# Second convolution's sum of squares: work divided between the scalar and vector engines, with new completion counts

A Trainium2 kernel in raw Bass, reviewed for correctness before it was run.

## The reference

~~~python
import numpy as np
import jax
import jax.numpy as jnp
def _softmax(x, axis=-1):
    return jax.nn.softmax(x, axis=axis)
def _gelu(x):
    return jax.nn.gelu(x, approximate=True)
def _silu(x):
    return jax.nn.silu(x)
def _sigmoid(x):
    return jax.nn.sigmoid(x)
def _layernorm(x, axis=-1, eps=1e-5):
    m = jnp.mean(x, axis=axis, keepdims=True)
    v = jnp.var(x, axis=axis, keepdims=True)
    return (x - m) / jnp.sqrt(v + eps)
def _scatter_add(tgt, idx, src, axis=0):
    return tgt.at[idx].add(src)
def _segment_sum(src, seg, n):
    return jax.ops.segment_sum(src, seg, n)
kernel_name = 'mk_conv_preact_d4_conv_nchw16_449c52'
def setup_inputs(seed: int = 0):
    np.random.seed(seed)
    _w = jnp.asarray
    def _rec_inputs():
        import jax
        import jax.numpy as jnp
        _gk = jax.random.key(seed)
        x = -0.000125 + 0.9999 * jax.random.normal(jax.random.fold_in(_gk, 1), (8, 16, 512, 512), jnp.float32)
        return x
    x = _rec_inputs()
    def _L0_conv_setup():
        import jax, jax.numpy as jnp
        import numpy as np
        from jax import lax
        K = 3
        P = 1
        _CONV_PAD = K - 1 - P
        def _rconv(a, w):
            return lax.conv_general_dilated(a, w, window_strides=(1, 1), padding=[(_CONV_PAD, _CONV_PAD), (_CONV_PAD, _CONV_PAD)], dimension_numbers=('NCHW', 'OIHW', 'NCHW'))
        key = jax.random.key(seed)
        k1, k2, k3, k4, k5 = jax.random.split(key, 5)
        N, C_IN, C_OUT, H, W = (8, 16, 16, 512, 512)
        x = jax.random.normal(k1, (N, C_IN, H, W), dtype=jnp.float32)
        scale = 1.0 / np.sqrt(C_IN * K * K)
        w_real = jax.random.normal(k2, (C_IN, C_OUT, K, K), dtype=jnp.float32) * scale
        w_imag = jax.random.normal(k3, (C_IN, C_OUT, K, K), dtype=jnp.float32) * scale
        b_real = jax.random.normal(k4, (C_OUT,), dtype=jnp.float32) * scale
        b_imag = jax.random.normal(k5, (C_OUT,), dtype=jnp.float32) * scale
        return {'x': x, 'w_real': w_real, 'w_imag': w_imag, 'b_real': b_real, 'b_imag': b_imag}
    _L0_conv_all = _L0_conv_setup()
    _L0_conv_in = {k: v for k, v in _L0_conv_all.items() if k in ('w_real', 'w_imag', 'b_real', 'b_imag', )}
    del _L0_conv_all
    def _L1_conv_setup():
        import jax, jax.numpy as jnp
        import numpy as np
        key = jax.random.key(seed)
        uvs = jax.random.normal(key, (16, 16, 512, 256), dtype=jnp.float32)
        return {'uvs': uvs}
    _L1_conv_all = _L1_conv_setup()
    _L1_conv_in = {k: v for k, v in _L1_conv_all.items() if k in ()}
    del _L1_conv_all
    def _L2_conv_setup():
        import jax, jax.numpy as jnp
        import numpy as np
        B, CIN, COUT, H, W_ = (8, 16, 16, 1024, 1024)
        KH = KW = 3
        PH = PW = 1
        key = jax.random.key(seed)
        kx, kw = jax.random.split(key)
        x = jax.random.normal(kx, (B, CIN, H, W_), dtype=jnp.float32)
        Wt = jax.random.normal(kw, (COUT, CIN, KH, KW), dtype=jnp.float32) * 0.1
        return {'x': x, 'W': Wt}
    _L2_conv_all = _L2_conv_setup()
    _L2_conv_in = {k: v for k, v in _L2_conv_all.items() if k in ('W', )}
    del _L2_conv_all
    def _L3_conv_setup():
        import jax, jax.numpy as jnp
        import numpy as np
        from jax import lax
        C_OUT, C_IN, KH, KW = (16, 16, 3, 3)
        STRIDE = (1, 1)
        PADDING = ((1, 1), (1, 1))
        DILATION = (1, 1)
        key = jax.random.key(seed)
        kx, kw = jax.random.split(key)
        x = jax.random.normal(kx, (8, C_IN, 512, 512), dtype=jnp.float32)
        weight = jax.random.normal(kw, (C_OUT, C_IN * KH * KW), dtype=jnp.float32) * 0.1
        return {'x': x, 'weight': weight}
    _L3_conv_all = _L3_conv_setup()
    _L3_conv_in = {k: v for k, v in _L3_conv_all.items() if k in ('weight', )}
    del _L3_conv_all
    return {
        "x": x,
        "L0_conv_w_real": _L0_conv_in["w_real"],
        "L0_conv_w_imag": _L0_conv_in["w_imag"],
        "L0_conv_b_real": _L0_conv_in["b_real"],
        "L0_conv_b_imag": _L0_conv_in["b_imag"],
        "L2_conv_W": _L2_conv_in["W"],
        "L3_conv_weight": _L3_conv_in["weight"],
    }
def reference(x, L0_conv_w_real, L0_conv_w_imag, L0_conv_b_real, L0_conv_b_imag, L2_conv_W, L3_conv_weight):
    import jax
    import jax.numpy as jnp
    def _L0_conv_ref(x, w_real, w_imag, b_real, b_imag):
        import jax, jax.numpy as jnp
        import numpy as np
        from jax import lax
        K = 3
        P = 1
        _CONV_PAD = K - 1 - P
        def _rconv(a, w):
            return lax.conv_general_dilated(a, w, window_strides=(1, 1), padding=[(_CONV_PAD, _CONV_PAD), (_CONV_PAD, _CONV_PAD)], dimension_numbers=('NCHW', 'OIHW', 'NCHW'))
        X = jnp.fft.rfftn(x, axes=(-2, -1), norm='backward')
        Xr, Xi = (jnp.real(X), jnp.imag(X))
        wr = jnp.transpose(jnp.flip(w_real, axis=(-2, -1)), (1, 0, 2, 3))
        wi = jnp.transpose(jnp.flip(w_imag, axis=(-2, -1)), (1, 0, 2, 3))
        Yr = _rconv(Xr, wr) - _rconv(Xi, wi) + b_real[:, None, None]
        Yi = _rconv(Xr, wi) + _rconv(Xi, wr) + b_imag[:, None, None]
        Y = lax.complex(Yr, Yi)
        return jnp.fft.irfftn(Y, axes=(-2, -1), norm='backward')
    def _L1_conv_ref(uvs):
        import jax, jax.numpy as jnp
        import numpy as np
        u, v = jnp.split(uvs, 2, axis=1)
        left_gate = jax.nn.relu(jnp.sign(jnp.einsum('bkmd,bkd->bkm', u, v.sum(axis=2))))[..., None]
        right_gate = jax.nn.relu(jnp.sign(jnp.einsum('bknd,bkd->bkn', v, u.sum(axis=2))))[..., None]
        return jnp.concatenate([left_gate * u, right_gate * v], axis=1)
    def _L2_conv_ref(x, W):
        import jax, jax.numpy as jnp
        import numpy as np
        B, CIN, COUT, H, W_ = (8, 16, 16, 1024, 1024)
        KH = KW = 3
        PH = PW = 1
        return jax.lax.conv_general_dilated(x, W, window_strides=(1, 1), padding=((PH, PH), (PW, PW)), dimension_numbers=('NCHW', 'OIHW', 'NCHW'))
    def _L3_conv_ref(x, weight):
        import jax, jax.numpy as jnp
        import numpy as np
        from jax import lax
        C_OUT, C_IN, KH, KW = (16, 16, 3, 3)
        STRIDE = (1, 1)
        PADDING = ((1, 1), (1, 1))
        DILATION = (1, 1)
        w = weight.reshape(C_OUT, C_IN, KH, KW)
        out = lax.conv_general_dilated(x, w, window_strides=STRIDE, padding=PADDING, rhs_dilation=DILATION, dimension_numbers=('NCHW', 'OIHW', 'NCHW'), feature_group_count=1)
        return out
    def _gn(v, G=8, eps=1e-5):
        B_, C_, H_, W_ = v.shape
        g = v.reshape(B_, G, C_ // G, H_, W_)
        m = jnp.mean(g, axis=(2, 3, 4), keepdims=True)
        s = jnp.var(g, axis=(2, 3, 4), keepdims=True)
        return ((g - m) / jnp.sqrt(s + eps)).reshape(v.shape)
    def _ln_c(v, eps=1e-6):
        m = jnp.mean(v, axis=1, keepdims=True)
        s = jnp.var(v, axis=1, keepdims=True)
        return (v - m) / jnp.sqrt(s + eps)
    def _ln_t(v, eps=1e-5):
        m = jnp.mean(v, axis=-1, keepdims=True)
        s = jnp.var(v, axis=-1, keepdims=True)
        return (v - m) / jnp.sqrt(s + eps)
    def _to_tokens(v):
        B_, C_, H_, W_ = v.shape
        return v.reshape(B_, C_, H_ * W_).transpose(0, 2, 1)
    def _from_tokens(t, like):
        B_, C_, H_, W_ = like.shape
        return t.transpose(0, 2, 1).reshape(B_, C_, H_, W_)
    x = x + _L0_conv_ref(_gn(x), L0_conv_w_real, L0_conv_w_imag, L0_conv_b_real, L0_conv_b_imag)
    x = x + _L1_conv_ref(_gn(x))
    x = x + _L2_conv_ref(_gn(x), L2_conv_W)
    x = x + _L3_conv_ref(_gn(x), L3_conv_weight)
    return x
_drawn_inputs = setup_inputs
def setup_inputs(seed=0):
    import zlib
    import numpy as np
    out = dict(_drawn_inputs(seed))
    spreads = {}
    factors = {'L0_conv_b_real': 200.0, 'L0_conv_b_imag': 200.0}
    for name, (base, spread) in spreads.items():
        noise = np.random.default_rng([zlib.crc32(name.encode()), seed]).standard_normal(out[name].shape)
        drawn = base * np.exp(spread * noise) if base else spread * noise
        out[name] = jnp.asarray(drawn.astype(out[name].dtype))
    for name, factor in factors.items():
        out[name] = (out[name] * factor).astype(out[name].dtype)
    return out
~~~

## The kernel before

This version passed the check below.

Parts that the change does not touch are left out, as marked.

~~~python
from contextlib import ExitStack
import numpy as np
import concourse.bass as bass
from concourse import mybir
F32 = mybir.dt.float32
ALU = mybir.AluOpType
ACT = mybir.ActivationFunctionType
AX_X = mybir.AxisListType.X
B, C, N = 8, 16, 512
P = 128
HP = P // 2
ROWS = 8
STRIPS = N // ROWS
UNROLL = 4
TILES = 4
TM = P // TILES
EPS = 1e-5
HALF = N // 2
NG = 24
HW_ = HALF + NG
TAPS = 3
GROUP = 4
GROUPS = STRIPS // GROUP
SLOTS3 = 2 * GROUP
STORES = 16 * GROUPS // 2
WIDE = N + 2
PAIRS = STRIPS // 2
DEPTH = 4
LAG = TAPS + 1
CONVOLVED = 1 + 2 * PAIRS
EVICTED = 1 + 2 * STRIPS
GATES_AHEAD = 3 * GROUP
PREPARING = (8, 16)
DOT_CREDIT = 2
FREE = 1
MIXED_CREDIT = 2
AHEAD = 3
H_CREDIT = 8
T_CREDIT = 2
TABLES = 8
KINDS = 7
A_CREDIT = 4
AXB, AXC, AXS = 0, 1, 2
ZR = 96
# ... lines 45 to 156 left out
DVE_B = 6
MOMENTS = 5
Z_STEPS = 36
DVE_PREPS = 91
def program(nc, x, t_eye, t_hil, t_fix, t_trig, t_strip, t_rows, t_gsel, t_zsel, t_fold, t_partner, t_eye_mix,
            t_eye_conv, t_small, t_bias, w_mix, w_u, w_bias, w_conv, out):
    with ExitStack() as ctx:
        def sb(name, *shape):
            return ctx.enter_context(nc.sbuf_tensor(name, list(shape), F32))
        def sem(name):
            return ctx.enter_context(nc.semaphore(name))
        ps = ctx.enter_context(nc.psum_tensor("ps", [P, 8, 512], F32))
        BU = (0, 1, 7)
        BT, BH, BE, BZ = 0, 1, 6, 7
        BY, BV, BX = 0, 4, 6
        stat = ps[:, BE, 16:32]
        BTAIL = 7
# ... lines 174 to 195 left out
        SHARED = 2 * UNROLL * N + UNROLL * N + 2 * N + N + UNROLL * 2 * 3 * TM + TABLES * (P + HP)
# ... lines 197 to 212 left out
        cout = shared[:, 0:SLOTS3 * N].rearrange("p (k w) -> p k w", w=N)
        junk = part("p (q w) -> p (q w)", q=2, w=HALF)
        wst = part("p (k v a m) -> p k v a m", k=UNROLL, v=2, a=3, m=TM)
        strip = part("p (k w) -> p k w", k=TABLES, w=P + HP)
# ... lines 217 to 220 left out
        work = sb("work", P, 3, N)
        vc, vs, vy = (work[:, k, :] for k in range(3))
        shifted = work[:].rearrange("p a w -> p (a w)")[:, 0:3 * KINDS * STRIPS].rearrange("p (j k s) -> p j k s", j=3, k=KINDS)
        sums = sb("sums", P, 2, STRIPS)
# ... lines 225 to 227 left out
        u = sb("u", P, N)
        cols = sb("cols", P, 8, STRIPS + 1)
        vec = sb("vec", P, 32)
        red = sb("red", P, GROUP)
        s_const = sem("constants_loaded")
        s_setup = sem("setup_steps")
        s_based = sem("setup_done")
        s_pool = sem("pool_zeroed")
        s_cols, s_sp, s_act = sem("tail_columns_zeroed"), sem("sp_slots_free"), sem("act_slots_free")
        s_dve, s_pad = sem("gates_may_start"), sem("pads_may_change")
        a_loaded = [sem(f"a_loaded{k}") for k in range(UNROLL)]
        a_table = [sem(f"a_table{k}") for k in range(UNROLL)]
        a_squared, a_projected = sem("a_squared"), sem("a_projected")
        z_steps = sem("z_steps")
        v_xsq = sem("x_squares")
        d_prep, v_var, a_root = sem("dve_prep_steps"), sem("var_ready"), sem("root_ready")
        a_kept, p_zt = sem("column_sums_kept"), sem("pe_zt")
        p_stat, p_zin, p_zh, p_u = sem("pe_stat"), sem("pe_zin"), sem("pe_zh"), sem("pe_u")
        v_sums0, v_zt, v_scaled, v_z, v_u = sem("sums0"), sem("zt_ready"), sem("mix_scaled"), sem("z_ready"), sem("u_ready")
        x_loaded = [sem(f"x_loaded{k}") for k in range(UNROLL)]
        tab_loaded = [sem(f"tab_loaded{k}") for k in range(TABLES)]
        turned, xt_ready, h_done = sem("turned"), sem("xt_ready"), sem("h_done")
        planes_ready, mixed, v_copied = sem("planes_ready"), sem("mixed"), sem("v_copied")
        f_ready, e_done = sem("edge_terms_ready"), sem("e_done")
        b_steps, y_evicted, y_squared = sem("b_steps"), sem("y_evicted"), sem("y_squared")
        v_zc, p_cols, a_cols = sem("column_planes"), sem("pe_column_sums"), sem("column_sums_of_y_kept")
        v_sums1, p_stat1, v_colv = sem("sums1"), sem("pe_stat1"), sem("colv_ready")
        dotted = sem("dotted")
        v_sums2, p_stat2, v_conv2 = sem("sums2"), sem("pe_stat2"), sem("conv2_weights")
        gated, v_gates = sem("gated"), sem("gates_ready")
        c_stored = [sem(f"out_stored{k}") for k in range(SLOTS3)]
        pads_zeroed, v_pads, pair_due, halved = sem("pads_zeroed"), sem("pads3_ready"), sem("conv_pair_due"), sem("conv_pair_halved")
        convolved, evicted, c_squared, c_reduced = sem("convolved"), sem("evicted"), sem("c_squared"), sem("c_reduced")
        v_sums3, p_stat3, v_conv3, p_bias3, v_bias3 = sem("sums3"), sem("pe_stat3"), sem("conv3_weights"), sem("pe_bias3"), sem("bias3")
        block = ctx.enter_context(nc.Block())
        MEAN, RS, NEGM, VAR, MZ, MEANP, SV, BIAS3, SVQ, EPS_Q, COLQ, KQ = 0, 1, 2, 3, 5, 6, 7, 9, 10, 26, 28, 30
        ST, ST1, CM, XSQ, ZSUM, ZV = 12, 14, 16, 17, 18, 20
        def v1(k, p0=0, p1=P):
            return vec[p0:p1, k:k + 1]
        assert STRIPS % UNROLL == 0 and UNROLL == GROUP == TILES
        G_OUT, G_Z, G_PART = (0, 128), (128, 128 + ZR), (128 + ZR, 256 + ZR)
        split_in = lambda a: a.rearrange("p (w q) -> p q w", q=2)
        halves = lambda a: a.rearrange("p (q w) -> p q w", q=2)
        def strip_of(s):
            return x1[:, bass.ds(s, 1), 1:1 + N].rearrange("p a w -> p (a w)")
        def banks2(n):
            return 2 * (n % DEPTH), 2 * (n % DEPTH) + 1
        def banks3(n):
            return banks2(n if n < PREPARING[0] or n >= PREPARING[1] else 1 + n % 2)
        def ev(i, n):
            return i * EVICTED + n + FREE
        @block.sync
        def _(sp):
            for dst, src in ((eye[:], t_eye), (hil[:], t_hil), (fix[:], t_fix), (trig[:], t_trig),
                             (gsel[:], t_gsel), (zsel[:], t_zsel), (fold[:], t_fold), (conv_w[:], w_conv), (conv_eye[:], t_eye_conv), (partner[:], t_partner),
                             (small[:], t_small), (bias_w[:], w_bias), (eye_mix[:], t_eye_mix), (row_trig[:], t_rows),
                             (x1f[:, 0:576], w_mix.rearrange("p a b c d -> p (a b c d)")),
# ... lines 285 to 287 left out
            def load_x(i, s, pair, k):
                sp.wait_ge(mixed, i * PAIRS + pair - 1 + MIXED_CREDIT)
                if type(s) is int:
                    sp.sem_inc(s_sp, 1)
                sp.dma_start(xin[:, k % UNROLL, :], x[i].rearrange("c (s r) w -> s r c w", r=ROWS)[s]).then_inc(x_loaded[k % UNROLL], 16)
            def load_table(i, s, pair, k):
# ... lines 294 to 300 left out
            for k in range(SLOTS3):
                sp.sem_inc(c_stored[k], FREE)
            def load_next(image, s, t, k):
                sp.wait_ge(a_squared, t + 1)
# ... lines 305 to 313 left out
            def image(i, more):
                def feed(pair, slot):
                    if more:
                        for e in range(2):
                            load_next(i + 1, pair * 2 + e, i * STRIPS + pair * 2 + e + STRIPS, (slot + e) % UNROLL)
                    if type(pair) is not int or pair + AHEAD < PAIRS:
                        load_pair(i, pair + AHEAD, (slot + 2 * AHEAD) % TABLES)
                for pair in range(1, AHEAD):
                    load_pair(i, pair, 2 * pair)
                with sp.Fori(0, PAIRS // UNROLL - 1) as j:
                    for k in range(UNROLL):
                        feed(j * UNROLL + k, 2 * k)
                for pair in range(PAIRS - UNROLL, PAIRS):
                    feed(pair, 2 * pair % TABLES)
                if more:
                    load_pair(i + 1, 0, 0)
                with sp.Fori(0, GROUPS // 2) as j:
                    for k in range(SLOTS3):
                        sp.wait_ge(evicted, ev(i, 1 + STRIPS + j * SLOTS3 + k + 1))
                        sp.dma_start(out[i].rearrange("c (s r) w -> s r c w", r=ROWS)[j * SLOTS3 + k], cout[:, k, :]).then_inc(c_stored[k], 16)
            with sp.Fori(0, B - 1) as i:
                image(i, True)
            image(B - 1, False)
            for k in range(SLOTS3):
                sp.wait_ge(c_stored[k], B * STORES + FREE)
        @block.gpsimd
        def _(pool):
            nc.gpsimd.memset(u[:], 0.0).then_inc(s_pool, 1)
            nc.gpsimd.memset(u_base[:], 0.0).then_inc(s_pool, 1)
            with pool.Fori(0, B) as i:
                pool.wait_ge(v_colv, i + 1)
                pool.sem_inc(s_pad, 1)
                nc.gpsimd.memset(x1[:, :, 0:WIDE:WIDE - 1], 0.0).then_inc(pads_zeroed, 1)
        @block.scalar
        def _(act):
            act.sem_inc(a_squared, A_CREDIT)
            act.sem_inc(evicted, FREE)
            act.sem_inc(y_squared, FREE)
            act.sem_inc(xt_ready, FREE)
            def square_next(s, t, loads, k):
                act.wait_ge(a_loaded[k], loads * 16)
                nc.scalar.activation(junk, xa[:, k, :], ACT.Square, accum_out=cols[:, 6, bass.ds(s, 1)]).then_inc(a_squared, 1)
            with act.Fori(0, STRIPS // UNROLL) as j:
                for k in range(UNROLL):
                    act.wait_ge(a_squared, j * UNROLL + k + A_CREDIT)
                    square_next(j * UNROLL + k, j * UNROLL + k, j + 1, k)
            def keep(n):
                act.wait_ge(a_projected, n * STRIPS + STRIPS + A_CREDIT)
                nc.scalar.activation(halves(zz[:]), split_in(ps[:, BZ, :]), ACT.Identity).then_inc(a_kept, 1)
            keep(0)
            def root(i, n, dst, p1=P):
                act.wait_ge(v_var, i * MOMENTS + n + 1)
                nc.scalar.activation(v1(dst + 1, 0, p1), v1(dst + 3, 0, p1), ACT.Sqrt).then_inc(a_root, 1)
            def keep_parts(n):
                act.wait_ge(p_cols, 3 * n + 1)
                nc.scalar.activation(vsb[0:ZR, 0, :], ps[0:ZR, BT, :], ACT.Identity).then_inc(a_cols, 1)
                nc.scalar.activation(vsb[0:ZR, 1, :], ps[0:ZR, BH, :], ACT.Identity).then_inc(a_cols, 1)
            def keep_turned(n):
                act.wait_ge(p_cols, 3 * n + 2)
                nc.scalar.activation(vt, ps[:, BZ, :].rearrange("p (a b) -> p a b", a=4), ACT.Identity).then_inc(a_cols, 1)
            def keep_sums(n):
                act.wait_ge(p_cols, 3 * n + 3)
                for q in range(2):
                    nc.scalar.activation(split_in(colv)[:, q, :], split_in(ps[:, BT, :])[:, q, :], ACT.Identity,
                                         accum_out=v1(COLQ + q)).then_inc(a_cols, 1)
            root(0, 0, 0)
            root(0, 1, ZV, ZR)
# ... lines 381 to 383 left out
            def image(i, more):
                act.wait_ge(v_scaled, i + 1)
                u0 = i * (STRIPS // UNROLL)
                t0 = i * STRIPS
                def turned_out(s, e):
# ... lines 389 to 393 left out
                def evict(s, e, bank):
                    act.wait_ge(h_done, t0 + s + 1 + H_CREDIT)
                    for q in range(2):
                        ins = nc.scalar.activation(split_in(strip_of(s))[:, q, :], split_in(ps[:, bank, :])[:, q, :], ACT.Identity, bias=v1(MEAN),
                                                   accum_out=sums[:, q, bass.ds(s, 1)])
                    ins.then_inc(y_evicted, 1)
                def squares(s, k, uses):
                    for e in range(2):
                        act.wait_ge(y_evicted, t0 + s + e + 1)
                        act.wait_ge(y_squared, t0 + s + e + FREE)
                        if e == 0:
                            act.wait_ge(a_squared, t0 + STRIPS + s + A_CREDIT if more else B * STRIPS + A_CREDIT)
                        nc.scalar.activation(junk, strip_of(s + e), ACT.Square, accum_out=cols[:, 1, bass.ds(s + e, 1)]).then_inc(y_squared, 1)
                    if more:
                        for e in range(2):
                            act.wait_ge(y_squared, t0 + s + 2 + FREE)
                            act.wait_ge(a_squared, t0 + STRIPS + s + e + A_CREDIT)
                            square_next(s + e, t0 + STRIPS + s + e, u0 + STRIPS // UNROLL + uses + 1, k + e)
                def step(t, odd, uses):
                    for e in range(2):
# ... lines 414 to 416 left out
                for e in range(2):
                    turned_out(e, e)
                with act.Fori(0, PAIRS // 2 - 1) as j:
                    step(j * 2 + 1, 1, j)
                    step(j * 2 + 2, 0, j)
                step(PAIRS - 1, 1, PAIRS // 2 - 1)
                for e in range(2):
                    evict(STRIPS - 2 + e, e, BY + 2 + e)
                squares(STRIPS - 2, 2, PAIRS // 2 - 1)
                if more:
                    keep(i + 1)
                act.wait_ge(y_squared, t0 + STRIPS + FREE)
                if more:
                    act.wait_ge(a_squared, t0 + 2 * STRIPS + A_CREDIT)
                root(i, 2, 0)
                root(i, 3, ZV)
                act.wait_ge(convolved, i * CONVOLVED + 1)
                nc.scalar.activation(tail[:], ps[0:C, BTAIL, :], ACT.Identity, bias=v1(MEANP, 0, C),
                                     accum_out=cols[0:C, 2, STRIPS:STRIPS + 1]).then_inc(evicted, 1)
                def evict2(n, banks):
                    for k in range(2):
                        s = STRIPS - 2 + k - n * 2
                        act.wait_ge(convolved, i * CONVOLVED + 1 + n + 1)
                        nc.scalar.activation(strip_of(s), ps[:, banks[k], :], ACT.Identity, bias=v1(MEANP),
                                             accum_out=cols[:, 2, bass.ds(s, 1)]).then_inc(evicted, 1)
                def evict3(n, banks, e, use):
                    for k in range(2):
                        o = e * 2 + k
                        act.wait_ge(convolved, i * CONVOLVED + 1 + PAIRS + n + 1)
                        act.wait_ge(c_stored[o], i * STORES + use * 16 + FREE)
                        for h in range(1 + k):
                            to, of = (slice(0, P), slice(0, P)) if k == 0 else (slice(HP * h, HP * h + HP), slice(HP - HP * h, P - HP * h))
                            ins = nc.scalar.activation(cout[to, o, :], ps[of, banks[k], :], ACT.Identity, bias=v1(BIAS3, to.start, to.stop))
                        ins.then_inc(evicted, 1)
                with act.Fori(0, PAIRS // DEPTH) as j:
                    for e in range(DEPTH):
                        evict2(j * DEPTH + e, banks2(e))
                root(i, 4, ZV)
                act.wait_ge(v_bias3, i + 1)
                with act.Fori(0, PREPARING[0] // DEPTH) as j:
                    for e in range(DEPTH):
                        evict3(j * DEPTH + e, banks2(e), e, j)
                for n in range(PREPARING[0], PREPARING[1]):
                    if more and n == PREPARING[0] + 4:
                        keep_parts(i + 1)
                    if more and n == PREPARING[0] + 6:
                        keep_turned(i + 1)
                        keep_sums(i + 1)
                    evict3(n, banks3(n), n % DEPTH, n // DEPTH)
                    if more and n == PREPARING[0] + 1:
                        root(i + 1, 0, 0)
                        root(i + 1, 1, ZV, ZR)
                with act.Fori(PREPARING[1] // DEPTH, PAIRS // DEPTH) as j:
                    for e in range(DEPTH):
                        evict3(j * DEPTH + e, banks2(e), e, j)
            with act.Fori(0, B - 1) as i:
                image(i, True)
            image(B - 1, False)
        @block.vector
        def _(dve):
            V = nc.vector
            dve.sem_inc(c_squared, 2)
            dve.sem_inc(dotted, DOT_CREDIT)
            V.memset(cols[:, 2:4, STRIPS:STRIPS + 1], 0.0).then_inc(s_cols, 1)
            dve.sem_inc(c_reduced, FREE)
            st = Steps(dve, s_setup, 0)
            dve.wait_ge(s_const, 17 * 16)
            dve.wait_ge(s_pool, 2)
            wm = x1f[:, 0:576].rearrange("p (a b c d) -> p a b c d", a=3, b=3, c=2)
            wu = x1f[0:ZR, 1536:1824].rearrange("p (a b c d) -> p a b c d", a=3, b=3, c=2)
            tmp = x1f[:, 4096:8192]
            q3 = tmp[:, 0:576].rearrange("p (j b c d) -> p j b c d", j=3, b=3, c=2)
            pm = tmp[:, 1152:1152 + 384].rearrange("p (j f c d) -> p j f c d", j=3, f=2, c=2)
            fl = lambda a: a.rearrange("p b c d -> p (b c d)")
            st.did(V.tensor_copy(fl(q3[:, 0]), fl(wm[:, 1])))
            st.did(V.tensor_tensor(fl(q3[:, 1]), fl(wm[:, 2]), fl(wm[:, 0]), ALU.add))
            st.then(V.tensor_tensor(fl(q3[:, 2]), fl(wm[:, 2]), fl(wm[:, 0]), ALU.subtract))
            for j in range(3):
                for f, op in enumerate((ALU.add, ALU.subtract)):
                    st.did(V.tensor_tensor(pm[:, j, f], q3[:, j, 2], q3[:, j, 0], op))
            st.settle()
            for j in range(3):
                re, im = ((1, 0), (1, 1)) if j < 2 else ((1, 1), (-1, 0))
                for kind in range(2):
                    for a in range(3):
                        which, sgn = ((re, 1), (im, -1))[kind] if a != AXC else ((im, 1), (re, 1))[kind]
                        src = q3[:, j, 1, which[1]] if a == AXS else pm[:, j, a, which[1]]
                        st.did(V.tensor_scalar(mix_base[:, j, kind, a, :], src, float(which[0] * sgn), None, ALU.mult))
            pu = tmp[0:ZR, 2048:2048 + 192].rearrange("p (k f c d) -> p k f c d", k=3, f=2, c=2)
# ... lines 506 to 539 left out
            def take_next(n):
                dve.wait_ge(a_squared, n * STRIPS + STRIPS + A_CREDIT)
                V.tensor_reduce(v1(XSQ), cols[:, 6, 0:STRIPS], AX_X, ALU.add).then_inc(v_xsq, 1)
            take_next(0)
            def prepare(n):
# ... lines 545 to 557 left out
                dve.wait_ge(v_scaled, n + 1)
                zs, zhs, zg = vc, vs, gt
                c.did(V.tensor_scalar(zs[0:ZR, :], ps[0:ZR, BT, :], v1(MZ, 0, ZR), v1(ZV + 1, 0, ZR), ALU.subtract, ALU.mult))
                for q in range(2):
# ... lines 562 to 591 left out
            def image(i, more):
# ... lines 593 to 595 left out
                def make_planes(b, s, k, loads, pair):
                    dve.wait_ge(x_loaded[k], loads * 16)
                    dve.wait_ge(mixed, i * PAIRS + pair - 1 + MIXED_CREDIT)
                    fg = lambda a: a.rearrange("p v a o -> p (v a o)")
                    halves_in = lambda a, q: split_in(a)[:, q, :]
# ... lines 601 to 611 left out
                def copy_v(s, e, pair):
                    dve.wait_ge(mixed, i * PAIRS + pair + 1 + MIXED_CREDIT)
                    dve.wait_ge(turned, t0 + s - 1 + T_CREDIT)
                    V.tensor_copy(vsb[:, e, :], ps[:, BV + e, :]).then_inc(v_copied, 1)
                def slots_stored(first, n):
                    for k in range(first, first + n):
                        dve.wait_ge(c_stored[k], i * STORES + FREE)
                        dve.sem_inc(s_dve, 1)
                u0 = i * (STRIPS // UNROLL)
                steps_of = lambda s: Steps(dve, b_steps, (t0 + s) * DVE_B)
                def dot(s, odd):
                    dve.wait_ge(y_evicted, t0 + s + 1)
                    dve.wait_ge(dotted, t0 + s - 1 + DOT_CREDIT)
                    V.scalar_tensor_tensor((vc, vy)[odd], strip_of(s), 1.0, colv, ALU.mult, ALU.mult,
                                           accum_out=cols[:, 2, bass.ds(s, 1)]).then_inc(dotted, 1)
                def dots(pair):
                    for e in range(2):
                        dot(pair * 2 + e, e)
                def step(pair, odd, uses, last=False, dotting=True):
                    for e in range(2):
                        if not last:
                            s, k = pair * 2 + 2 + e, 2 * (1 - odd) + e
                            b = steps_of(s)
                            make_planes(b, s, k, u0 + uses + 1, pair + 1)
                            assert b.n == DVE_B, b.n
                        if e == 0:
# ... lines 638 to 642 left out
                for k in range(2):
                    make_planes(steps_of(k), k, k, u0 + 1, 0)
                slots_stored(SLOTS3 // 2, SLOTS3 // 2)
                step(0, 0, 0, dotting=False)
                step(1, 1, 1, dotting=False)
                dve.wait_ge(a_cols, 5 * i + 5)
                dve.sem_inc(s_dve, 1)
                with dve.Fori(1, PAIRS // 2 - 1) as j:
                    step(j * 2, 0, j)
                    step(j * 2 + 1, 1, j + 1)
                step(PAIRS - 2, 0, PAIRS // 2 - 1)
                step(PAIRS - 1, 1, PAIRS // 2, last=True)
                dots(PAIRS - 2)
                dots(PAIRS - 1)
                dve.wait_ge(dotted, t0 + STRIPS + DOT_CREDIT)
                dve.wait_ge(b_steps, (t0 + STRIPS) * DVE_B)
# ... lines 659 to 675 left out
                dve.wait_ge(y_evicted, t0 + STRIPS)
                dve.wait_ge(y_squared, t0 + STRIPS + FREE)
                w1, w2 = (work[:, k, 0:2 * STRIPS].rearrange("p (q s) -> p q s", q=2) for k in range(2))
                c.did(V.scalar_tensor_tensor(w1, edge[:], float(HALF), sums[:], ALU.mult, ALU.add))
                c.then(V.scalar_tensor_tensor(w2, edge[:], float(HALF) / 2, sums[:], ALU.mult, ALU.add))
                c.did(V.tensor_tensor(cols[:, 0, 0:STRIPS], w1[:, 0, :], w1[:, 1, :], ALU.add))
                c.then(V.scalar_tensor_tensor(w2, w2, 2.0, edge[:], ALU.mult, ALU.mult))
                c.then(V.tensor_tensor(cols[:, 1, 0:STRIPS], cols[:, 1, 0:STRIPS], w2[:, 0, :], ALU.add))
                c.then(V.tensor_tensor(cols[:, 1, 0:STRIPS], cols[:, 1, 0:STRIPS], w2[:, 1, :], ALU.add))
                c.did(V.tensor_reduce(v1(ST1), cols[:, 0, 0:STRIPS], AX_X, ALU.add))
                V.tensor_reduce(v1(ST1 + 1), cols[:, 1, 0:STRIPS], AX_X, ALU.add).then_inc(v_sums1, 1)
                dve.wait_ge(p_stat1, i + 1)
                c.then(V.tensor_scalar(v1(MEANP), stat[:, 2:3], float(-N), None, ALU.mult))
# ... lines 689 to 695 left out
                c.settle()
                S, Q, D, GA, A_, B_, T1, T2 = (cols[:, k, 0:STRIPS] for k in range(8))
                c.then(V.tensor_tensor(v1(SV), v1(SVQ), v1(SVQ + 1), ALU.add))
                c.then(V.tensor_tensor(v1(SV), v1(SV), v1(0), ALU.mult))
# ... lines 700 to 715 left out
                V.tensor_reduce(v1(ST + 1), T2, AX_X, ALU.add).then_inc(v_sums2, 1)
                dve.wait_ge(p_stat2, i + 1)
                c.then(V.tensor_copy(v1(MEANP), stat[:, 0:1]))
                c.did(V.tensor_scalar(B_, B_, v1(MEANP), None, ALU.subtract))
                for q in range(2):
                    c.did(V.tensor_tensor(gate_b[:, q, :], A_, edge[:, q, :], ALU.mult))
                c.settle()
                c.did(V.tensor_tensor(gate_b[:, 0, :], gate_b[:, 0, :], B_, ALU.add))
                V.tensor_tensor(gate_b[:, 1, :], gate_b[:, 1, :], B_, ALU.add).then_inc(v_gates, 1)
                moments(i, c, 3, stat[:, 0:2], ZV)
                def conv_weights(layer, done):
                    flat_c = lambda a: a.rearrange("p k f o -> p (k f o)")
                    V.scalar_tensor_tensor(flat_c(conv_s[:]), flat_c(conv_w[:, layer]), v1(ZV + 1),
                                           flat_c(conv_eye[:, layer]), ALU.mult, ALU.add).then_inc(done, 1)
                conv_weights(0, v_conv2)
                dve.wait_ge(v_gates, i + 1)
                dve.sem_inc(s_dve, 1)
                def gate(k):
                    s = STRIPS - 1 - k
                    for q in range(2):
                        of = split_in(strip_of(s))[:, q, :]
                        ins = V.tensor_scalar(of, of, cols[:, 4, bass.ds(s, 1)], gate_b[:, q, bass.ds(s, 1)], ALU.mult, ALU.add)
                    ins.then_inc(gated, 1)
                def squares(j):
                    dve.wait_ge(c_reduced, u0 + j + FREE)
                    for k in range(GROUP):
                        s = j * -GROUP + (STRIPS - 2 - 2 * (k // 2) + k % 2)
                        n = i * STRIPS + j * GROUP + k
                        dve.wait_ge(evicted, ev(i, 1 + j * GROUP + k + 1))
                        dve.wait_ge(c_squared, n + 1)
                        V.scalar_tensor_tensor((vc, vs)[k % 2], strip_of(s), 1.0, strip_of(s), ALU.mult, ALU.mult,
                                               accum_out=red[:, k:k + 1]).then_inc(c_squared, 1)
                    dve.wait_ge(c_squared, i * STRIPS + j * GROUP + GROUP + 2)
                    V.tensor_copy(cols[:, 3, bass.ds(j * GROUP, GROUP)], red[:, 0:GROUP]).then_inc(c_reduced, 1)
                with dve.Fori(0, GATES_AHEAD) as k:
                    gate(k)
                with dve.Fori(0, GROUPS - GATES_AHEAD // GROUP) as j:
                    for k in range(GROUP):
                        gate(j * GROUP + GATES_AHEAD + k)
                    squares(j)
                for j in range(GROUPS - GATES_AHEAD // GROUP, GROUPS):
                    squares(j)
                dve.wait_ge(c_reduced, u0 + GROUPS + FREE)
                dve.wait_ge(c_squared, (i + 1) * STRIPS + 2)
                c.did(V.scalar_tensor_tensor(vc[0:C, :], tail[:], 1.0, tail[:], ALU.mult, ALU.mult, accum_out=cols[0:C, 3, STRIPS:STRIPS + 1]))
                c.did(V.memset(cols[0:C, 2, 0:1], 0.0))
                c.then(V.memset(cols[0:C, 3, STRIPS - 2:STRIPS - 1], 0.0))
                for q in (2, 3):
                    V.tensor_reduce(v1(ST + q - 2), cols[:, q, :], AX_X, ALU.add).then_inc(v_sums3, 1)
                dve.wait_ge(p_stat3, i + 1)
                c.then(V.tensor_copy(v1(CM), stat[:, 0:1]))
                flat_t = trig[:].rearrange("p a w -> p (a w)")
                c.did(V.tensor_scalar(x1[:, :, 0:WIDE:WIDE - 1], flat_t[:, 0:2 * STRIPS + 2].rearrange("p (s e) -> p s e", e=2), 0.0, v1(CM), ALU.mult, ALU.add))
                c.did(V.tensor_scalar(x1[0:C, 0, 1:1 + N], trig[0:C, 0, :], 0.0, v1(CM, 0, C), ALU.mult, ALU.add))
                c.then(V.tensor_scalar(x1[0:TM, STRIPS, 1:1 + N], trig[0:TM, 0, :], 0.0, v1(CM, 0, TM), ALU.mult, ALU.add))
                V.tensor_copy(x1[0:C, STRIPS, 1:1 + N], tail[:]).then_inc(v_pads, 1)
                moments(i, c, 4, stat[:, 0:2], ZV)
                conv_weights(1, v_conv3)
                dve.wait_ge(p_bias3, i + 1)
                V.scalar_tensor_tensor(v1(BIAS3), stat[:, 4:5], -1.0 / TILES, v1(CM), ALU.mult, ALU.add).then_inc(v_bias3, 1)
                assert c.n == DVE_PREPS, c.n
                if more:
                    prepare(i + 1)
            with dve.Fori(0, B - 1) as i:
                image(i, True)
            image(B - 1, False)
        @block.tensor
        def _(pe):
            pe.sem_inc(a_projected, A_CREDIT)
            pe.sem_inc(mixed, MIXED_CREDIT)
            pe.sem_inc(h_done, H_CREDIT)
            pe.sem_inc(turned, T_CREDIT)
            pe.wait_ge(s_const, 17 * 16)
            def chunk(k):
# ... lines 790 to 828 left out
            def prepare_u(n):
                pe.wait_ge(v_z, n + 1)
                for a in range(3):
                    pe.matmul(ps[0:48, BU[a], :], u_base[:, 2 * a, :], vc[0:ZR, :], start=True, stop=False)
                    pe.matmul(ps[0:48, BU[a], :], u_base[:, 2 * a + 1, :], vs[0:ZR, :], start=False, stop=True)
                for e, (k, g0) in enumerate(((0, 0), (1, 12), (2, 6), (3, 18))):
                    mm = pe.matmul(ps[0:48, BE, 0:6], u_base[:, k, :], gt[0:ZR, g0:g0 + 6], start=(e == 0), stop=(e == 3))
                mm.then_inc(p_u, 1)
            def column_parts(n):
                pe.wait_ge(v_u, n + 1)
                pe.sem_inc(pair_due, 1)
                pe.wait_ge(v_zc, 3 * n + 3)
                pe.sem_inc(pair_due, 1)
                for a in range(3):
                    for v in range(2):
# ... lines 844 to 866 left out
            def image(i, more):
# ... lines 868 to 894 left out
                def hilbert(s, e, odd):
                    pe.wait_ge(xt_ready, t0 + s + 1 + FREE)
                    for q in range(4):
                        mm = pe.matmul(split_in(ps[:, BY + 2 * odd + e, :])[:, int(q < 2), :], xt[:, e, q, :], hil[:, q, 0:HALF],
                                       start=False, stop=True, skip_group_check=True)
                    mm.then_inc(h_done, 1)
                def turn(s, e):
                    pe.wait_ge(v_copied, t0 + s + 1)
                    pe.wait_ge(xt_ready, t0 + s + FREE)
                    for q in range(4):
                        mm = pe.transpose(ps[:, BX, q * P:(q + 1) * P], chunk(q)(vsb[:, e, :]), eye[:])
                    mm.then_inc(turned, 1)
                def project_next(k, table, uses, first):
                    if more:
                        for slot in (k, k + 1):
                            pe.wait_ge(a_loaded[slot], (u0 + STRIPS // UNROLL + uses + 1) * 16)
                        project(k, table, first)
                def step(t, odd, uses, table, table_uses, first=False):
# ... lines 913 to 919 left out
                pe.wait_ge(a_cols, 5 * i + 5)
                pe.wait_ge(evicted, ev(i, 0))
                mix(0, 0)
                for e in range(2):
# ... lines 924 to 953 left out
                def taps(n, p, banks, outputs, second, kw, done=None):
# ... lines 955 to 962 left out
                    if kw == TAPS - 1:
                        mm.then_inc((halved, convolved)[second], 1)
                def outputs2(s):
                    at, before = 2 * (s % 2), (s - 1, (TILES - 1 + 2 * ((s - 1) % 2)) % TILES) if s else None
# ... lines 967 to 975 left out
                for kw in range(TAPS):
                    mm = pe.matmul(ps[0:TM, BTAIL, :], conv_s[TM:2 * TM, kw, 0, :], x1[TM:2 * TM, STRIPS - 1, kw:kw + N], start=(kw == 0), stop=(kw == TAPS - 1))
                mm.then_inc(convolved, 1)
                for slot in range(PAIRS * TAPS + LAG):
                    n, kw = slot // TAPS, slot % TAPS
                    if n < PAIRS:
                        if kw == 0:
                            pe.wait_ge(gated, i * STRIPS + min(STRIPS, 2 * n + 3))
                            due()
                            if n >= DEPTH - 1:
                                pe.wait_ge(evicted, ev(i, 1 + 2 * (n - DEPTH + 1)))
                                due()
                        taps(n, PAIRS - 1 - n, banks2(n), outputs2, 0, kw)
                    n, kw = (slot - LAG) // TAPS, (slot - LAG) % TAPS
                    if n >= 0:
                        if kw == 0:
                            pe.wait_ge(halved, i * (2 * PAIRS) + n + 1)
                            due()
                        taps(n, PAIRS - 1 - n, banks2(n), outputs2, 1, kw)
# ... lines 995 to 1005 left out
                def first3(n, kw):
                    if kw == 0:
# ... lines 1008 to 1011 left out
                        if before:
                            pe.wait_ge(evicted, ev(i, 1 + STRIPS + 2 * before[-1] + 2))
                            due()
                    taps(n, n, banks3(n), outputs3, 0, kw)
                def second3(n, kw):
                    if kw == 0:
                        pe.wait_ge(halved, i * (2 * PAIRS) + PAIRS + n + 1)
                        due()
                    taps(n, n, banks3(n), outputs3, 1, kw)
# ... lines 1021 to 1027 left out
                for n in range(*PREPARING, 2):
# ... lines 1029 to 1032 left out
                    if more and n == PREPARING[0]:
                        pe.wait_ge(evicted, ev(i, 1 + STRIPS + 2 * n))
                        due()
                        prepare_z(i + 1)
# ... lines 1037 to 1057 left out
def kernel(x, L0_conv_w_real, L0_conv_w_imag, L0_conv_b_real, L0_conv_b_imag, L2_conv_W, L3_conv_weight):
# ... lines 1059 to 1067 left out
    args = {n: nc.dram_tensor(n, v.shape, _mybir.dt.from_np(v.dtype), kind="ExternalInput").ap() for n, v in arrays.items()}
    args["out"] = nc.dram_tensor("out", (B, C, N, N), _mybir.dt.float32, kind="ExternalOutput").ap()
# ... lines 1070 to 1073 left out
~~~

## The change

The squares of the second convolution's output, needed for the last group norm, were all taken on the vector engine and passed through a small staging tile. The change gives the odd strip of each pair to the scalar engine, which squares it with `ACT.Square` right after evicting it. The vector engine keeps the even strip and accumulates straight into `cols[:, 3, ...]`. A new semaphore `a_squared2` replaces `c_reduced`, and `c_squared` now counts one square per pair, so the vector engine carries less work while the convolution runs.

~~~diff
--- before.py
+++ after.py
@@ -256,9 +256,9 @@
         v_sums2, p_stat2, v_conv2 = sem("sums2"), sem("pe_stat2"), sem("conv2_weights")
         gated, v_gates = sem("gated"), sem("gates_ready")
         c_stored = [sem(f"out_stored{k}") for k in range(SLOTS3)]
         pads_zeroed, v_pads, pair_due, halved = sem("pads_zeroed"), sem("pads3_ready"), sem("conv_pair_due"), sem("conv_pair_halved")
-        convolved, evicted, c_squared, c_reduced = sem("convolved"), sem("evicted"), sem("c_squared"), sem("c_reduced")
+        convolved, evicted, c_squared, a_squared2 = sem("convolved"), sem("evicted"), sem("c_squared"), sem("squared_by_act")
         v_sums3, p_stat3, v_conv3, p_bias3, v_bias3 = sem("sums3"), sem("pe_stat3"), sem("conv3_weights"), sem("pe_bias3"), sem("bias3")
         block = ctx.enter_context(nc.Block())
         MEAN, RS, NEGM, VAR, MZ, MEANP, SV, BIAS3, SVQ, EPS_Q, COLQ, KQ = 0, 1, 2, 3, 5, 6, 7, 9, 10, 26, 28, 30
         ST, ST1, CM, XSQ, ZSUM, ZV = 12, 14, 16, 17, 18, 20
@@ -347,8 +347,9 @@
         @block.scalar
         def _(act):
             act.sem_inc(a_squared, A_CREDIT)
             act.sem_inc(evicted, FREE)
+            act.sem_inc(a_squared2, FREE)
             act.sem_inc(y_squared, FREE)
             act.sem_inc(xt_ready, FREE)
             def square_next(s, t, loads, k):
                 act.wait_ge(a_loaded[k], loads * 16)
@@ -438,8 +439,12 @@
                         s = STRIPS - 2 + k - n * 2
                         act.wait_ge(convolved, i * CONVOLVED + 1 + n + 1)
                         nc.scalar.activation(strip_of(s), ps[:, banks[k], :], ACT.Identity, bias=v1(MEANP),
                                              accum_out=cols[:, 2, bass.ds(s, 1)]).then_inc(evicted, 1)
+                    s = STRIPS - 1 - n * 2
+                    act.wait_ge(evicted, ev(i, 1 + n * 2 + 2))
+                    act.wait_ge(a_squared2, i * PAIRS + n + FREE)
+                    nc.scalar.activation(junk, strip_of(s), ACT.Square, accum_out=cols[:, 3, bass.ds(n * 2 + 1, 1)]).then_inc(a_squared2, 1)
                 def evict3(n, banks, e, use):
                     for k in range(2):
                         o = e * 2 + k
                         act.wait_ge(convolved, i * CONVOLVED + 1 + PAIRS + n + 1)
@@ -477,9 +482,8 @@
             V = nc.vector
             dve.sem_inc(c_squared, 2)
             dve.sem_inc(dotted, DOT_CREDIT)
             V.memset(cols[:, 2:4, STRIPS:STRIPS + 1], 0.0).then_inc(s_cols, 1)
-            dve.sem_inc(c_reduced, FREE)
             st = Steps(dve, s_setup, 0)
             dve.wait_ge(s_const, 17 * 16)
             dve.wait_ge(s_pool, 2)
             wm = x1f[:, 0:576].rearrange("p (a b c d) -> p a b c d", a=3, b=3, c=2)
@@ -736,28 +740,25 @@
                         of = split_in(strip_of(s))[:, q, :]
                         ins = V.tensor_scalar(of, of, cols[:, 4, bass.ds(s, 1)], gate_b[:, q, bass.ds(s, 1)], ALU.mult, ALU.add)
                     ins.then_inc(gated, 1)
                 def squares(j):
-                    dve.wait_ge(c_reduced, u0 + j + FREE)
-                    for k in range(GROUP):
-                        s = j * -GROUP + (STRIPS - 2 - 2 * (k // 2) + k % 2)
-                        n = i * STRIPS + j * GROUP + k
-                        dve.wait_ge(evicted, ev(i, 1 + j * GROUP + k + 1))
+                    for e in range(GROUP // 2):
+                        s = j * -GROUP + (STRIPS - 2 - 2 * e)
+                        n = i * PAIRS + j * (GROUP // 2) + e
+                        dve.wait_ge(evicted, ev(i, 1 + j * GROUP + 2 * e + 1))
                         dve.wait_ge(c_squared, n + 1)
-                        V.scalar_tensor_tensor((vc, vs)[k % 2], strip_of(s), 1.0, strip_of(s), ALU.mult, ALU.mult,
-                                               accum_out=red[:, k:k + 1]).then_inc(c_squared, 1)
-                    dve.wait_ge(c_squared, i * STRIPS + j * GROUP + GROUP + 2)
-                    V.tensor_copy(cols[:, 3, bass.ds(j * GROUP, GROUP)], red[:, 0:GROUP]).then_inc(c_reduced, 1)
+                        V.scalar_tensor_tensor((vc, vs)[e], strip_of(s), 1.0, strip_of(s), ALU.mult, ALU.mult,
+                                               accum_out=cols[:, 3, bass.ds(j * GROUP + 2 * e, 1)]).then_inc(c_squared, 1)
                 with dve.Fori(0, GATES_AHEAD) as k:
                     gate(k)
                 with dve.Fori(0, GROUPS - GATES_AHEAD // GROUP) as j:
                     for k in range(GROUP):
                         gate(j * GROUP + GATES_AHEAD + k)
                     squares(j)
                 for j in range(GROUPS - GATES_AHEAD // GROUP, GROUPS):
                     squares(j)
-                dve.wait_ge(c_reduced, u0 + GROUPS + FREE)
-                dve.wait_ge(c_squared, (i + 1) * STRIPS + 2)
+                dve.wait_ge(c_squared, (i + 1) * PAIRS + 2)
+                dve.wait_ge(a_squared2, (i + 1) * PAIRS + FREE)
                 c.did(V.scalar_tensor_tensor(vc[0:C, :], tail[:], 1.0, tail[:], ALU.mult, ALU.mult, accum_out=cols[0:C, 3, STRIPS:STRIPS + 1]))
                 c.did(V.memset(cols[0:C, 2, 0:1], 0.0))
                 c.then(V.memset(cols[0:C, 3, STRIPS - 2:STRIPS - 1], 0.0))
                 for q in (2, 3):
~~~

## The check

The check is the build for the chip, then a run in the instruction-level simulator with its race detector on. The run must end, and the outputs must be finite and agree with the reference within bounds. The ways it can end:

A. it passes
B. a data race: two accesses to the same memory (SBUF, PSUM or DRAM) that nothing orders, a PSUM bank conflict among them
C. a semaphore race: a wait that different increments can meet, or an increment or clear that is not ordered with a wait and can change what the wait sees
D. deadlock or hang: instructions wait on each other for ever, whether the build finds the cycle, the simulator stops, or the run times out
E. NaN or inf turns up in an output or on the way
F. wrong values: finite, but they differ from the reference by more than the check allows
G. a read of memory that was never written or still holds another tile's data, or an access out of bounds
H. the build refuses the kernel: no space, an operand or instruction that the hardware rules do not allow, or a check of the builder such as low-precision accumulation
I. the chip stops the program with an error

## The review, before the run

**Coverage of the columns.** The scalar engine squares `s = STRIPS - 1 - n * 2` into column `n * 2 + 1`, for n = 0..31. The vector engine squares `j * -GROUP + (STRIPS - 2 - 2 * e)` into `j * GROUP + 2 * e`. Together they fill columns 0..63 once each, in the old order. Strip 0 falls at j=15, e=1, column 62, which is the column that `V.memset(cols[0:C, 3, STRIPS - 2:STRIPS - 1], 0.0)` clears. Safe.

**`evicted`.** It starts at FREE and takes one tail increment, then two per pair. After pair n it holds `i*EVICTED + 1 + 2n + 2 + FREE`. The scalar engine waits for `ev(i, 1 + n * 2 + 2)`, so its read follows its own write. The vector engine waits for `1 + j*GROUP + 2*e + 1`, which with n = 2j+e is the pair's first eviction, the strip it reads.

Its last direct wait reaches only 64 evictions of the image, where the old code reached 65. Strip 1's eviction and its `cols[:, 2, 1]` are covered transitively. The scalar engine waits for 65 before its last square, and the vector engine waits for that square with `dve.wait_ge(a_squared2, (i + 1) * PAIRS + FREE)`. The reduction, `v_pads` and the third convolution follow this wait.

**`a_squared2`.** There are 8 trips of 4 `evict2` calls, so 32 increments per image. The scalar wait `i * PAIRS + n + FREE` demands all earlier squares, and the vector wait demands all 32. Both count exactly.

**`c_squared`.** The initial value is 2, and the wait is n+1 with n = i*32 + 2j + e. At least n-1 squares are then done, so square n-2, the last user of `(vc, vs)[e]`, has finished. The final wait `(i + 1) * PAIRS + 2` drains all of them before `vc` and column 62 are written again. Dropping `red` removes the group barrier, and nothing visible needs it.

**`junk`.** Before the first new square, the scalar engine has waited for `y_squared` at `t0 + STRIPS + FREE` and for all outstanding `a_squared`. Within the phase, `a_squared2` orders the writes. The next image's `junk` write comes after `act.wait_ge(v_bias3, i + 1)`. The vector engine raises that only after waiting for all of `a_squared2`. The same chain covers `cout` if the regions touch. No visible writer uses `junk` during the second convolution.

**`cols[:, 3]` as `GA`.** The scalar engine now writes a row the vector engine used for the gates. Its first square needs `evicted`, then `convolved`, then `gated`, and the gates are issued after `v_gates`. The visible code between `v_sums2` and the gates reads `A_`, `B_` and `edge`, with a `c.settle()`, but not `GA`. Even and odd columns are disjoint bytes.

**Strips in `x1`.** A strip is evicted whole before it is squared. Later vector writes to pads and to strip 0 follow both final waits. Next-image writes by the scalar engine follow `v_bias3`.

**Deadlock.** `squares(j)` waits for at most 4j+4 evictions, when 16+4j gates have been issued, capped at 64. Pair n = 2j+1 starts with a wait for `gated` at 4j+5, and its `convolved` increment is issued after the first taps of pair n+2, if there is one, which wait for 4j+9 (both capped at 64). The scalar square waits only on earlier scalar instructions. No cycle appears.

**PSUM.** The new square reads and writes SBUF only, so bank use does not change.

**Forms and numerics.** `activation(junk, strip_of(...), ACT.Square, accum_out=cols[...])` and a vector `accum_out` into a dynamic column both occur already in `squares` and `dot`. The ScalarE table page (the Trainium skill) lists square among the functions with a 1 ULP budget. The number of `c` steps is unchanged, so `DVE_PREPS` holds.

**Least trust.** The left-out lines deserve it: a remaining use of `c_reduced`, a wait on `c_squared` that still counts STRIPS per image, or an alias of `junk` live during the gates. The visible uses are all updated, and the views shown give no such alias.

Chances: A 0.91, B 0.04, C 0.01, D 0.01, E 0.005, F 0.01, G 0.005, H 0.01, I 0.0.

Forecast: A

## The result

The version passed the check. It also gave the right result on a Trainium2 chip.

## Which parts matter

Each of these was run through the same check:

- the change without its part at lines 442 to 442 (from `def evict3(n, banks, e, use):`) of the kernel before: deadlocked ("DeadlockException: Deadlock detected! / simulate(): machine quiescent with 44 timeline(s) still parked — deadlock: /   core 0 I-1070: parked on SemWait { wait: SyncWait { sync_type: semaphore, id: 163, ant_name: Some("colv_ready"), wait_mode: sem_ge_reg, wait_value: None, wait_reg: Some("Pool_tmp_1067") }, receive_overhead_ns: 8 }")

## Why

The version passed the check, race detector included, and gave the right result on a Trainium2 chip. One part was taken out in a run. The other counts below are worked from the code.

**The new producer and its consumer.** `a_squared2` starts at FREE = 1. Each of the 32 `evict2` calls per image ends with `.then_inc(a_squared2, 1)`. The vector engine waits with `dve.wait_ge(a_squared2, (i + 1) * PAIRS + FREE)`, which is 33 in image 0.

With the scalar squares left out, the semaphore stays at 1 and that wait is never met. This run deadlocked. In the scalar program the missing increments stand before `root(i, 4, ZV)` and `act.wait_ge(v_bias3, i + 1)`. In the vector program the wait on them stands before `v_sums3`, `moments(i, c, 4, ...)` and the increment of `v_bias3`. So the vector engine waits for an increment that no instruction makes. The scalar engine comes first to the `v_var` wait in `root(i, 4, ZV)` and only then to `v_bias3`; the vector engine never reaches `moments(i, c, 4, ...)` or the increment of `v_bias3`.

The printed line names the Pool wait on `colv_ready` instead, from `pool.wait_ge(v_colv, i + 1)`. The raise of `v_colv` is in lines left out, and the message gives no value. A second-trip wait, held up by a vector engine stuck in image 0, would fit but is not shown.

**Scalar read after scalar write.** `act.wait_ge(evicted, ev(i, 1 + n * 2 + 2))` asks for both evictions of pair n, after the tail's one, so strip `STRIPS - 1 - n * 2` is complete before it is squared. The Trainium skill's VectorE page reports stale reads on the chip between consecutive instructions of one engine with no semaphore. Asking for one eviction less would leave the odd strip's write unordered with its square (not run).

**The vector side's shorter wait.** The last `evicted` wait there, with j = 15 and e = 1, counts 64 evictions of the image where the old code counted 65. The last eviction writes strip 1 and `cols[:, 2, 1]`, and the vector engine later reduces that column. The order now comes through `a_squared2`: the scalar engine waits for 65 before its last square, and the vector engine waits for that square. Without the final `a_squared2` wait, the reductions would lose the order with this write and with the last odd column of row 3 (not run).

**Vector scratch.** `c_squared` starts at 2 and `dve.wait_ge(c_squared, n + 1)` leaves at least n-1 squares done. Square n therefore reuses `(vc, vs)[e]` after square n-2. The drain `(i + 1) * PAIRS + 2` is 34 in image 0 and equals 2 + 32. Left at `STRIPS`, it would ask for 66 and never be met (not run).

**Columns.** The scalar engine fills `n * 2 + 1` and the vector engine `j * GROUP + 2 * e`, so columns 0 to 63 are each written once. Strip 0 lands in column 62, the one whose first C rows are cleared by `V.memset(cols[0:C, 3, STRIPS - 2:STRIPS - 1], 0.0)`. On the vector side, a column index by strip would have put another strip's sums under that clear (not run).

**Scratch `junk`.** Earlier writes are drained by the `y_squared` and `a_squared` waits before `root(i, 2, 0)`. The scalar engine's later writes follow `v_bias3`, which the vector engine raises after its `a_squared2` wait.

The evidence does not show which of the other waits are needed, since none was left out alone. It also does not show whether the change saves time.

## On a chip

The chip gave the right result, so little is left open for this build and these inputs; how many runs that covers is not shown. A simulator pass alone would not settle when an engine's write becomes visible to its own next instruction, which the Trainium skill's VectorE page reports as stale without a semaphore. Here the code puts an `evicted` wait between the scalar engine's eviction and its square.

## The review in hindsight

The forecast of a pass was right. The deciding step was the review's remark that the vector engine's "last direct wait reaches only 64 evictions of the image, where the old code reached 65". It then closed this with the final `a_squared2` wait instead of stopping at the smaller number. There the change left the vector engine's direct wait on `evicted` one eviction shorter.

The count of 32 increments per image against `(i + 1) * PAIRS + FREE` was also worked out. The run without the scalar squares agrees with it: with the producer gone, the program stops.

The review placed its least trust in lines that are left out, such as a remaining use of `c_reduced` or an alias of `junk`. The pass shows that nothing there broke the check. No real flaw in the argument appears.

## What to carry to other kernels

When one engine's loop is divided between two, recount every wait on the old semaphore at its new rate, and let the consumer wait for both producers. Where a direct wait becomes shorter, find the chain that still covers the last write, and name its final wait. A missing producer may be reported at an engine far from it, as the Pool wait on `colv_ready` was here, so compare each semaphore's increments with its waits before reading the parked instruction as the cause.
